# A change to a kernel

A Trainium2 kernel in raw Bass. Each change is traced through the code before it is run; then its result is given, and at the end why.

## The inputs

The reference program's inputs, by name, type and shape:

~~~text
L0_attn_x: float32 [8, 512, 128]
L0_attn_Wd_q_w: float32 [128, 64]
L0_attn_Wd_q_b: float32 [64]
L0_attn_Wu_q_w: float32 [64, 128]
L0_attn_Wu_q_b: float32 [128]
L0_attn_Wq_r_w: float32 [64, 128]
L0_attn_Wq_r_b: float32 [128]
L0_attn_Wk_r_w: float32 [128, 128]
L0_attn_Wk_r_b: float32 [128]
L0_attn_Wd_kv_w: float32 [128, 64]
L0_attn_Wd_kv_b: float32 [64]
L0_attn_Wu_k_w: float32 [64, 128]
L0_attn_Wu_k_b: float32 [128]
L0_attn_Wu_v_w: float32 [64, 128]
L0_attn_Wu_v_b: float32 [128]
L0_attn_Wo_w: float32 [128, 128]
L0_attn_Wo_b: float32 [128]
L0_ffn_W_r: float32 [128, 128]
L0_ffn_W_k: float32 [128, 128]
L0_ffn_W_v: float32 [128, 128]
L0_ffn_mu_r: float32 [128]
L0_ffn_mu_k: float32 [128]
~~~

## The kernel

This version passes the check below. Parts that the changes do not touch are left out, as marked.

~~~python
from contextlib import ExitStack
import concourse.bass as bass
import numpy as np
from concourse import mybir
F32 = mybir.dt.float32
BF16 = mybir.dt.bfloat16
ACT = mybir.ActivationFunctionType
ALU = mybir.AluOpType
AX_X = mybir.AxisListType.X
P = 128
B, S, D = 8, 512, 128
H = 16
HD = D // H
DL = 64
T = S // P
UNITS = 4
HPU = H // UNITS
STEPS = 8
# ... lines 19 to 23 left out
ROWS = 96
MAX_AT = ROWS
VW = 32
EPS = 1e-5
SCALE = 1.0 / float(H + DL + DL) ** 0.5
TWO_ONES = float(np.array([0x3F803F80], np.uint32).view(np.float32)[0])
DMA = 16
DOWN, KROPE, KROPE_ROT, OUT, FFN_R, FFN_K, FFN_V, IDENT = range(8)
UP, QROPE, QROPE_ROT = range(3)
UP_V = 1
B_DOWN, B_UQ, B_QR, B_QR_ROT, B_UK, B_KR, B_KR_ROT, MU_R, MU_K, OMU_R, OMU_K = range(11)
# ... lines 35 to 37 left out
def build(nc, x, w_sq_dram, w_lat_dram, cols_dram, rows_dram, trig_dram, ident_dram, out):
    x_view = x.rearrange("b (t p) c -> b p t c", p=P)
    out_view = out.rearrange("b (t p) c -> b p t c", p=P)
    with ExitStack() as ctx:
# ... lines 42 to 45 left out
        def sem(name):
            return ctx.enter_context(nc.semaphore(name))
        w_sq = sb("w_sq", [P, 8, P])
        w_lat = sb("w_lat", [P, 3, P])
        cols = sb("cols", [P, 11])
# ... lines 51 to 53 left out
        half = sb("half", [P, T])
        x_in = [sb(f"x_in{i}", [P, T, D]) for i in range(2)]
        stats = sb("stats", [P, T, 6])
        mean_var = sb("mean_var", [P, T, 2])
        var_eps = sb("var_eps", [P, T])
        rstd = sb("rstd", [P, T])
        xn = sb("xn", [P, T, D])
        xT = sb("xT", [P, 1 + S])
        latT = sb("latT", [P, S])
# ... lines 63 to 65 left out
        full = {n: sb(f"{n}_full", [P, S]) for n in "qk"}
# ... lines 67 to 70 left out
        vals = [sb(f"vals{i}", [P, T, H, VW]) for i in range(2)]
        probs = sb("probs", [P, STEPS, 2, S])
        neg_max = [sb(f"neg_max{i}", [P, HPU * T]) for i in range(2)]
        max_rest = sb("max_rest", [P, HPU * T])
        max_cols = sb("max_cols", [P, P], BF16)
        max_parts = max_cols[:, 0:COLS_MAX].rearrange("p (k c) -> p k c", k=3)
        zeros = sb("zeros", [P, HPU * T])
# ... lines 78 to 83 left out
        attnT = sb("attnT", [P, S])
        mix_a = {n: sb(f"mix_a_{n}", [P, S]) for n in "rk"}
        mix_b = {n: sb(f"mix_b_{n}", [P, S]) for n in "rk"}
        mixed = {n: sb(f"mixed_{n}", [P, S]) for n in "rk"}
        gate = sb("gate", [P, T, D])
        relu = sb("relu", [P, S])
        relu_sq = sb("relu_sq", [P, S])
        gated = sb("gated", [P, T, D])
        x_bias = sb("x_bias", [P, T, D])
        base = [sb(f"base{i}", [P, T, D]) for i in range(2)]
        y = sb("y", [P, T, D])
        ps_max = [psum(f"ps_max{i}", [P, 2, S]) for i in range(2)]
        ps_exp = [psum(f"ps_exp{g}", [P, S]) for g in range(2)]
# ... lines 97 to 109 stand in the diff
        mv_ready = sem("mv_ready")
        var_ready = sem("var_ready")
        rstd_ready = sem("rstd_ready")
        xn_ready = sem("xn_ready")
        JOBS = ("xT", "k_cos", "k_sin", "lat", "k_lin", "q_cos", "q_sin", "q_lin", "vals",
                "ffn_r", "ffn_k", "ffn_v", "out", "max")
        ready = {n: sem(f"{n}_ready") for n in JOBS}
        taken = {n: sem(f"{n}_taken") for n in JOBS}
        rot_ready = {n: sem(f"{n}_rot_ready") for n in "qk"}
        part0_ready = {n: sem(f"{n}_part0_ready") for n in "qk"}
# ... lines 120 to 159 left out
        def softmax_begun(c):
            return not (isinstance(c, int) and c < 0)
        def ended(b):
            return isinstance(b, int) and b == B
        def first(b):
            return isinstance(b, int) and b == 0
# ... lines 166 to 168 left out
        def _(sp):
# ... lines 170 to 173 left out
            def load_x(n, par):
                sp.dma_start(x_in[par][:, :, :], x_view[n]).then_inc(x_landed, DMA)
            def spill(name, n):
                copies_read = value(STACKS * DMA * n)
                sp.wait_ge(part2_ready[name], n + 1)
                if not (isinstance(n, int) and n == 0):
                    sp.wait_ge(stacked[name], copies_read)
                for part in range(3):
                    sp.dma_start(spills[name][part].rearrange("d h q -> h d q"),
                                 parts[name][:, part, :]).then_inc(spilled[name], DMA)
            def stack(name, n, par):
                scores_read = value(SPB * (n - 1))
                sp.wait_ge(spilled[name], 3 * DMA * (n + 1))
                if not (isinstance(n, int) and n < 2):
                    sp.wait_ge(scores_ready[1], scores_read)
                dst = (q_stack if name == "q" else k_stack)[par]
                at = 0
                for q_part, count in RUNS:
# ... lines 192 to 195 left out
                    sp.dma_start(dst[at:at + HD * count, :, :], src).then_inc(stacked[name], DMA)
                    at += HD * count
            def stack_max(unit, u, par, x_read=None):
                sp.wait_ge(taken["max"], unit + 1)
                if x_read is not None:
                    sp.wait_ge(x_bias_ready, x_read)
                sp.dma_start(q_stack[par][MAX_AT:MAX_AT + 3, HPU * u:HPU * (u + 1), :],
                             max_rows[u % 2][:, :]).then_inc(max_stacked[u % 2], DMA)
            def spill_pv(b, u):
                sp.wait_ge(pv_taken, UNITS * b + u + 1)
                if u == 0 and not first(b):
                    sp.wait_ge(pv_gathered, 2 * DMA * b)
                sp.dma_start(pv_spill[u].rearrange("j r q -> (j r) q"),
                             pv[u % 2][:, :]).then_inc(pv_spilled[u % 2], DMA)
            def gather(b):
                attn_read = value(b)
                for spilled_half in pv_spilled:
                    sp.wait_ge(spilled_half, UNITS // 2 * DMA * (b + 1))
                if not first(b):
                    sp.wait_ge(attn_ready, attn_read)
                strips = pv_spill.rearrange("u j r q -> (u j) r q")
                sp.dma_start(num[:, :], strips[:, 0:HD, :]).then_inc(pv_gathered, DMA)
                sp.dma_start(den[:, :], strips[:, HD:HD + 1, :].rearrange("h o (k q) -> h (o k) q", q=DCH)
                             ).then_inc(pv_gathered, DMA)
            def spread_inverse(b):
                sp.wait_ge(rden_ready, b + 1)
                sp.dma_start(rden_spill.rearrange("h (k q) -> (h k) q", q=DCH),
                             rden_c[:, :]).then_inc(rden_spilled, DMA)
                sp.wait_ge(rden_spilled, DMA * (b + 1))
                src = rden_spill.rearrange("(h o) q -> h o q", o=1).to_broadcast([H, HD, S])
                sp.dma_start(rden[:, :], src).then_inc(rden_spread, DMA)
            def store(b):
                sp.wait_ge(taken["out"], b + 1)
                sp.dma_start(out_view[b], y[:, :, :]).then_inc(stored, DMA)
            def body(b, par):
                for o, c, cpar, s in steps(b, par):
                    more = not last(b)
                    if o == 0 and more:
                        load_x(b + 1, 1 - par)
                    if o % STEPS == 3 and softmax_begun(c) and s >= STEPS:
                        spill_pv(c, s // STEPS - 1)
# ... lines 237 to 267 stand in the diff
            batches(sp, body)
            spill_pv(B - 1, UNITS - 1)
            gather(B - 1)
            spread_inverse(B - 1)
            store(B - 1)
            sp.wait_ge(stored, DMA * B)
        CONSTS = 6 * DMA
# ... lines 275 to 335 stand in the diff
                pe.wait_ge(*before)
                pe.wait_ge(max_parts_ready, unit + 1)
                nc.tensor.transpose(ps_misc_bf[:, 0:P], max_cols[:, :], ident_bf[:, :]).then_inc(ready["max"], 1)
            def out_projection(b, before):
# ... lines 340 to 346 stand in the diff
                if r == 0:
                    pe.wait_ge(stacked["k"], STACKS * DMA * (b + 1))
                    pe.wait_ge(stacked["q"], STACKS * DMA * (b + 1))
                if not (first(b) and r < 2):
                    pe.wait_ge(row_max, SPB * b + r - 1)
                for g in range(2):
                    head, qt = 2 * (r // T) + g, r % T
                    last_mm = mm(ps_max[r % 2][:, g, :], q_stack[par][0:ROWS, head, qt * P:(qt + 1) * P],
                                 k_stack[par][0:ROWS, head, :], start=True, stop=True)
                last_mm.then_inc(raw_scores, 1)
            def scores_for_exp(b, par, s, g):
                u, kt, pp = s // STEPS, s % STEPS // 2, s % 2
                if s % STEPS == 0 and g == 0:
                    pe.wait_ge(max_stacked[u % 2], DMA * (UNITS // 2 * b + u // 2 + 1))
                if not (first(b) and s < 1):
                    pe.wait_ge(probs_ready[g], SPB * b + s)
                head = HPU * u + 2 * pp + g
                mm(ps_exp[g][:, :], k_stack[par][:, head, kt * P:(kt + 1) * P],
                   q_stack[par][:, head, :], start=True, stop=True).then_inc(scores_ready[g], 1)
            def probs_values(b, par, u, kt):
                pe.wait_ge(probs_ready[1], SPB * b + STEPS * u + 2 * kt + 2)
                if kt == 0 and not (first(b) and u == 0):
                    pe.wait_ge(pv_taken, UNITS * b + u)
                for j in range(HPU):
                    last_mm = mm(ps_pv[VW * j:VW * (j + 1), :], vals[par][:, kt, HPU * u + j, :],
                                 probs[:, 2 * kt + j // 2, j % 2, :], start=kt == 0, stop=kt == T - 1)
                last_mm.then_inc(pv_done, 1)
# ... lines 374 to 379 left out
            def body(b, par):
                n, more = b + 1, not last(b)
                for o, c, cpar, s in steps(b, par):
                    if softmax_begun(c):
                        scores_for_exp(c, cpar, s, 0)
                    ahead(c, cpar, s)
                    if softmax_begun(c):
                        u = s // STEPS
                        if s % STEPS in (3, 5, 7):
                            probs_values(c, cpar, u, (s % STEPS - 3) // 2)
                        elif s % STEPS == 1 and s > 1:
# ... lines 391 to 440 stand in the diff
            k_lin(0)
            q_cos(0)
# ... lines 443 to 453 stand in the diff
        @block.scalar
        def _(act):
            activation = nc.scalar.activation
            def take_xT(n):
                act.wait_ge(ready["xT"], n + 1)
# ... lines 459 to 470 stand in the diff
                if not (isinstance(n, int) and n == 0):
                    act.wait_ge(stacked[name], STACKS * DMA * n)
                activation(parts[name][:, 0, :], full[name][:, :], ACT.Copy).then_inc(part0_ready[name], 1)
            def part1(name, n):
                act.wait_ge(rest_ready[name], n + 1)
                activation(parts[name][:, 1, :], rest[name][:, :], ACT.Copy).then_inc(part1_ready[name], 1)
            def take_max(b, u):
                act.wait_ge(ready["max"], UNITS * b + u + 1)
                if not (first(b) and u < 2):
                    act.wait_ge(max_stacked[u % 2], DMA * (UNITS // 2 * b + u // 2))
                activation(max_rows[u % 2][:, :], ps_misc_bf[0:COLS_MAX, 0:P], ACT.Copy).then_inc(taken["max"], 1)
            def take_ffn_r(n):
# ... lines 483 to 494 stand in the diff
                    if g == 0 and not (first(b) and s < STEPS):
                        act.wait_ge(pv_done, T * (UNITS * b + s // STEPS - 1) + s % STEPS // 2 + 1)
                    activation(probs[:, s % STEPS, g, :], ps_exp[g][:, :], ACT.Exp,
                               scale=SCALE).then_inc(probs_ready[g], 1)
            def take_pv(b, u):
                act.wait_ge(pv_done, T * (UNITS * b + u + 1))
                if not (first(b) and u < 2):
                    act.wait_ge(pv_spilled[u % 2], DMA * (UNITS // 2 * b + u // 2))
                activation(pv[u % 2][:, :], ps_pv[:, :], ACT.Copy).then_inc(pv_taken, 1)
            def body(b, par):
                n, more = b + 1, not last(b)
                for o, c, cpar, s in steps(b, par):
                    if softmax_begun(c):
                        softmax_exp(c, s)
                        if s % STEPS == 2 and s > 2:
# ... lines 510 to 536 stand in the diff
            part0("q", 0)
            part1("q", 0)
            take_ffn_r(0)
            take_ffn_k(0)
            batches(act, body)
            take_pv(B - 1, UNITS - 1)
        @block.vector
        def _(dve):
            vec = nc.vector
            def layer_norm_stats(n, par):
                dve.wait_ge(x_landed, DMA * (n + 1))
                for t in range(T):
                    last_op = vec.bn_stats(stats[:, t, :], x_in[par][:, t, :])
                last_op.then_inc(stats_ready, 1)
            def mean_variance(n):
                for t in range(T):
                    last_op = vec.bn_aggr(mean_var[:, t, :], stats[:, t, :])
                last_op.then_inc(mv_ready, 1)
                dve.wait_ge(mv_ready, n + 1)
                vec.tensor_scalar(var_eps[:, :], mean_var[:, :, 1], EPS, None, ALU.add).then_inc(var_ready, 1)
            def layer_norm(n, par):
                dve.wait_ge(rstd_ready, n + 1)
                if not (isinstance(n, int) and n == 0):
                    dve.wait_ge(ready["xT"], n)
                for t in range(T):
                    last_op = vec.tensor_scalar(xn[:, t, :], x_in[par][:, t, :], mean_var[:, t, 0:1],
                                                rstd[:, t:t + 1], ALU.subtract, ALU.mult)
                last_op.then_inc(xn_ready, 1)
            def rope_half(name, which, n):
                job = f"{name}_{which}"
                dve.wait_ge(ready[job], n + 1)
                if not (isinstance(n, int) and n == 0):
# ... lines 569 to 575 stand in the diff
                dve.wait_ge(ready[f"{name}_lin"], n + 1)
                dve.wait_ge(rot_ready[name], n + 1)
# ... lines 578 to 584 stand in the diff
                if not (isinstance(n, int) and n < 2):
# ... lines 586 to 592 stand in the diff
                dve.wait_ge(ready["ffn_v"], n + 1)
# ... lines 594 to 600 stand in the diff
                if not first(b):
                    dve.wait_ge(rden_spilled, DMA * b)
                vec.reciprocal(rden_c[:, :], den[:, :]).then_inc(rden_ready, 1)
            def normalise(b):
                dve.wait_ge(rden_spread, DMA * (b + 1))
                if not first(b):
                    dve.wait_ge(ready["out"], b)
                vec.tensor_tensor(attnT[:, :], num[:, :], rden[:, :], ALU.mult).then_inc(attn_ready, 1)
            def finish(b, par):
                dve.wait_ge(ready["out"], b + 1)
# ... lines 611 to 617 stand in the diff
                if c == 0 and not (first(b) and unit < 2):
                    dve.wait_ge(max_parts_ready, UNITS * b + unit - 1)
                pair, qt = c // T, c % T
                dst = neg_max[unit % 2][:, :].rearrange("p (h t) -> p h t", t=T)
                vec.tensor_reduce(dst[:, 2 * pair:2 * pair + 2, qt], ps_max[r % 2][:, :, :], AX_X, ALU.max,
                                  negate=True).then_inc(row_max, 1)
            def ahead(b, s):
                r = s + LEAD
                if r < SPB:
                    reduce_rows(b, r)
                elif not last(b):
                    reduce_rows(b + 1, r - SPB)
            def body(b, par):
                n, more = b + 1, not last(b)
                for o, c, cpar, s in steps(b, par):
                    if more and o == 3:
# ... lines 634 to 644 stand in the diff
                            layer_norm_stats(n, 1 - par)
                        if o == 3:
# ... lines 647 to 689 stand in the diff
            normalise(B - 1)
            finish(B - 1, 1)
        @block.gpsimd
        def _(pool):
            gp = nc.gpsimd
            def inverse_std(n):
                pool.wait_ge(var_ready, n + 1)
                gp.tensor_tensor(rstd[:, :], var_eps[:, :], half[:, :], ALU.pow).then_inc(rstd_ready, 1)
            def add_halves(name, n):
                pool.wait_ge(taken[f"{name}_sin"], n + 1)
                if not (isinstance(n, int) and n == 0):
                    pool.wait_ge(taken[f"{name}_lin"], n)
                gp.tensor_tensor(rot[name][:, :], rot_c[name][:, :], rot_s[name][:, :],
                                 ALU.add).then_inc(rot_ready[name], 1)
            def rest_after_part0(name, n):
                pool.wait_ge(part0_ready[name], n + 1)
                gp.tensor_tensor(rest[name][:, :], full[name][:, :], parts[name][:, 0, :],
                                 ALU.subtract).then_inc(rest_ready[name], 1)
            def part2(name, n):
                pool.wait_ge(part1_ready[name], n + 1)
                gp.tensor_tensor(parts[name][:, 2, :], rest[name][:, :], parts[name][:, 1, :],
                                 ALU.subtract).then_inc(part2_ready[name], 1)
            def split_max(unit, u):
                pool.wait_ge(row_max, STEPS * (unit + 1))
                if not (isinstance(unit, int) and unit == 0):
                    pool.wait_ge(ready["max"], unit)
                src = neg_max[u % 2]
                gp.tensor_tensor(max_parts[:, 0, :], src[:, :], zeros[:, :],
                                 ALU.add).then_inc(max_split, 1)
                pool.wait_ge(max_split, 3 * unit + 1)
                gp.tensor_tensor(max_rest[:, :], src[:, :], max_parts[:, 0, :],
                                 ALU.subtract).then_inc(max_split, 1)
                pool.wait_ge(max_split, 3 * unit + 2)
                gp.tensor_tensor(max_parts[:, 1, :], max_rest[:, :], zeros[:, :],
                                 ALU.add).then_inc(max_split, 1)
                pool.wait_ge(max_split, 3 * unit + 3)
                gp.tensor_tensor(max_parts[:, 2, :], max_rest[:, :], max_parts[:, 1, :],
                                 ALU.subtract).then_inc(max_parts_ready, 1)
            def mix(name, n):
                mu, omu = (MU_R, OMU_R) if name == "r" else (MU_K, OMU_K)
                gp.tensor_scalar(mix_a[name][:, :], xT[:, 1:1 + S], cols[:, mu:mu + 1], 0.0,
                                 ALU.mult, ALU.add)
                gp.tensor_scalar(mix_b[name][:, :], xT[:, 0:S], cols[:, omu:omu + 1], 0.0,
                                 ALU.mult, ALU.add).then_inc(mix_half, 1)
                pool.wait_ge(mix_half, 2 * n + (1 if name == "r" else 2))
                if not (isinstance(n, int) and n == 0):
                    pool.wait_ge(ready[f"ffn_{name}"], n)
                gp.tensor_tensor(mixed[name][:, :], mix_a[name][:, :], mix_b[name][:, :],
                                 ALU.add).then_inc(mixed_ready[name], 1)
            def square(n):
                pool.wait_ge(taken["ffn_k"], n + 1)
                if not (isinstance(n, int) and n == 0):
                    pool.wait_ge(ready["ffn_v"], n)
                gp.tensor_tensor(relu_sq[:, :], relu[:, :], relu[:, :], ALU.mult).then_inc(relu_sq_ready, 1)
            def residual(n, par):
                for t in range(T):
                    last_op = gp.tensor_tensor(x_bias[:, t, :], x_in[par][:, t, :], rows[:, 1, :], ALU.add)
                last_op.then_inc(x_bias_ready, 1)
            def add_gated(n, par):
                pool.wait_ge(taken["ffn_v"], n + 1)
                pool.wait_ge(x_bias_ready, n + 1)
                if not (isinstance(n, int) and n < 2):
                    pool.wait_ge(taken["out"], n - 1)
                gp.tensor_tensor(base[par][:, :, :], x_bias[:, :, :], gated[:, :, :],
                                 ALU.add).then_inc(base_ready, 1)
            def body(b, par):
                n, more = b + 1, not last(b)
                for o, c, cpar, s in steps(b, par):
                    if o % STEPS == 3 and not ended(b):
                        split_max(UNITS * b + o // STEPS, o // STEPS)
# ... lines 760 to 780 stand in the diff
                            add_gated(n, 1 - par)
# ... lines 782 to 795 stand in the diff
            add_halves("q", 0)
            rest_after_part0("q", 0)
            part2("q", 0)
            pool.wait_ge(omu_ready, 1)
            mix("r", 0)
            mix("k", 0)
            square(0)
            residual(0, 0)
            add_gated(0, 0)
            clear_stacks(1)
            batches(pool, body)
def kernel(**inputs):
# ... lines 808 to 814 left out
    w_sq = np.stack([
        np.concatenate([w("attn_Wd_q_w"), w("attn_Wd_kv_w")], axis=1),
        w("attn_Wk_r_w"), w("attn_Wk_r_w")[:, swap], w("attn_Wo_w"),
        w("ffn_W_r").T, w("ffn_W_k").T, w("ffn_W_v").T, np.eye(D, dtype=np.float32),
    ], axis=1)
    w_lat = np.stack([
        np.concatenate([w("attn_Wu_q_w"), w("attn_Wu_k_w")], axis=0),
        np.concatenate([w("attn_Wq_r_w"), w("attn_Wu_v_w")], axis=0),
        np.concatenate([w("attn_Wq_r_w")[:, swap], np.zeros((DL, D), np.float32)], axis=0),
    ], axis=1)
    cols = np.stack([
# ... lines 826 to 836 left out
    arrays = {
        "x_dram": g["attn_x"], "w_sq_dram": w_sq, "w_lat_dram": w_lat, "cols_dram": cols,
# ... lines 839 to 848 left out
~~~

## The check

Each version is built for the chip and then run in the instruction-level simulator with its race detector on. The run must end, and the outputs must be finite and agree with the reference within bounds. A version can fail by a data race, a semaphore race, a deadlock, NaN or inf, wrong values, a read of memory that it has not written, or a refusal by the build. The simulator fills memory that was never written with NaN and refuses most reads of bytes that still belong to an earlier tile.

## Change 1, to the kernel above

~~~diff
--- before.py
+++ after.py
@@ -97,13 +97,25 @@
         ps_pv = psum("ps_pv", [P, S])
         ps_misc = psum("ps_misc", [P, S])
         ps_misc_bf = ps_misc[:, :].bitcast(BF16)
-        ps_tok = ps_misc[:, :].rearrange("p (t c) -> p t c", t=T)
+        first_bank = {
+            "xT": ps_misc[:, :], "k_cos": ps_exp[0][:, :], "k_sin": ps_exp[1][:, :], "lat": ps_pv[:, :],
+            "k_lin": ps_max[0][:, 0, :], "q_cos": ps_max[0][:, 1, :], "q_sin": ps_max[1][:, 0, :],
+            "q_lin": ps_max[1][:, 1, :], "vals": ps_misc[:, :], "ffn_r": ps_exp[0][:, :],
+            "ffn_k": ps_exp[1][:, :], "ffn_v": ps_pv[:, :],
+        }
+        def bank(job, n):
+            return first_bank[job] if isinstance(n, int) and n == 0 else ps_misc[:, :]
+        def tok(job, n):
+            return bank(job, n).rearrange("p (t c) -> p t c", t=T)
         spills = {n: nc.dram_tensor(f"{n}_spill", (3, HD, H, S), BF16, kind="Internal").ap() for n in "qk"}
         pv_spill = nc.dram_tensor("pv_spill", (UNITS, HPU, VW, S), F32, kind="Internal").ap()
         rden_spill = nc.dram_tensor("rden_spill", (H, S), F32, kind="Internal").ap()
+        ident_in = sem("ident_in")
         consts_in = sem("consts_in")
         fills = sem("fills")
+        vals_filled = sem("vals_filled")
         cleared = sem("cleared")
+        halved = sem("halved")
         omu_ready = sem("omu_ready")
         x_landed = sem("x_landed")
         stats_ready = sem("stats_ready")
@@ -237,31 +249,31 @@
                     elif o == 11 and not first(b):
                         spill_pv(b - 1, UNITS - 1)
                         gather(b - 1)
-                    if o % STEPS == 5 and not ended(b):
+                    if o % STEPS == 6 and not ended(b):
                         stack_max(UNITS * b + o // STEPS, o // STEPS, par,
-                                  x_read=b + 1 if o == 29 else None)
+                                  x_read=b + 1 if o == 30 else None)
                     if more:
-                        if o == 15:
+                        if o == 18:
                             spill("k", b + 1)
-                        if o == 16:
+                        if o == 19:
                             stack("k", b + 1, 1 - par)
-                        if o == 21:
+                        if o == 23:
                             spill("q", b + 1)
-                        if o == 22:
                             stack("q", b + 1, 1 - par)
                     if not first(b) and not ended(b):
-                        if o == 15:
+                        if o == 16:
                             spread_inverse(b - 1)
-                        if o == 24:
+                        if o == 25:
                             store(b - 1)
             sp.dma_start(x_in[0][:, :, :], x_view[0]).then_inc(x_landed, DMA)
-            sp.dma_start(w_sq[:, :, :], w_sq_dram).then_inc(consts_in, DMA)
+            sp.dma_start(w_sq[:, IDENT, :], w_sq_dram[:, IDENT, :]).then_inc(ident_in, DMA)
+            sp.dma_start(w_sq[:, 0:IDENT, :], w_sq_dram[:, 0:IDENT, :]).then_inc(consts_in, DMA)
+            sp.dma_start(w_lat[:, :, :], w_lat_dram).then_inc(consts_in, DMA)
             sp.dma_start(cols[:, 0:9], cols_dram).then_inc(consts_in, DMA)
             sp.dma_start(trig[:, :, :], trig_dram).then_inc(consts_in, DMA)
-            sp.dma_start(w_lat[:, :, :], w_lat_dram).then_inc(consts_in, DMA)
             sp.dma_start(rows[:, :, :], rows_dram).then_inc(consts_in, DMA)
             sp.dma_start(ident_bf[:, :], ident_dram).then_inc(consts_in, DMA)
-            sp.wait_ge(fills, 3)
+            sp.wait_ge(cleared, 3)
             for name in "kq":
                 spill(name, 0)
                 stack(name, 0, 0)
@@ -275,61 +287,64 @@
         @block.tensor
         def _(pe):
             mm = nc.tensor.matmul
-            def project(job, w, rhs):
-                mm(ps_misc[:, :], w, rhs, start=True, stop=True).then_inc(ready[job], 1)
+            def project(job, n, w, rhs):
+                mm(bank(job, n), w, rhs, start=True, stop=True).then_inc(ready[job], 1)
             def transpose_x(n):
                 pe.wait_ge(xn_ready, n + 1)
                 if not (isinstance(n, int) and n == 0):
                     pe.wait_ge(taken["max"], UNITS * (n - 1) + 1)
                 for t in range(T):
-                    last_mm = nc.tensor.transpose(ps_tok[:, t, :], xn[:, t, :], w_sq[:, IDENT, :])
+                    last_mm = nc.tensor.transpose(tok("xT", n)[:, t, :], xn[:, t, :], w_sq[:, IDENT, :])
                 last_mm.then_inc(ready["xT"], 1)
+            def bank_free(job_before, n):
+                if not (isinstance(n, int) and n == 0):
+                    pe.wait_ge(taken[job_before], n + 1)
             def k_cos(n):
                 pe.wait_ge(taken["xT"], n + 1)
-                project("k_cos", w_sq[:, KROPE, :], xT[:, 1:1 + S])
+                project("k_cos", n, w_sq[:, KROPE, :], xT[:, 1:1 + S])
             def k_sin(n):
-                pe.wait_ge(taken["k_cos"], n + 1)
-                project("k_sin", w_sq[:, KROPE_ROT, :], xT[:, 1:1 + S])
+                bank_free("k_cos", n)
+                project("k_sin", n, w_sq[:, KROPE_ROT, :], xT[:, 1:1 + S])
             def latents(n):
-                pe.wait_ge(taken["k_sin"], n + 1)
-                project("lat", w_sq[:, DOWN, :], xT[:, 1:1 + S])
-            def k_lin(n):
+                bank_free("k_sin", n)
+                project("lat", n, w_sq[:, DOWN, :], xT[:, 1:1 + S])
+            def k_lin(n, after_max=False):
                 pe.wait_ge(taken["lat"], n + 1)
-                project("k_lin", w_lat[DL:P, UP, :], latT[DL:P, :])
+                if after_max:
+                    pe.wait_ge(taken["max"], UNITS * (n - 1) + 2)
+                project("k_lin", n, w_lat[DL:P, UP, :], latT[DL:P, :])
             def q_cos(n):
-                if isinstance(n, int) and n == 0:
-                    pe.wait_ge(taken["k_lin"], 1)
-                else:
-                    pe.wait_ge(taken["max"], UNITS * (n - 1) + 2)
-                project("q_cos", w_lat[0:DL, QROPE, :], latT[0:DL, :])
+                bank_free("k_lin", n)
+                project("q_cos", n, w_lat[0:DL, QROPE, :], latT[0:DL, :])
             def q_sin(n):
-                pe.wait_ge(taken["q_cos"], n + 1)
-                project("q_sin", w_lat[0:DL, QROPE_ROT, :], latT[0:DL, :])
+                bank_free("q_cos", n)
+                project("q_sin", n, w_lat[0:DL, QROPE_ROT, :], latT[0:DL, :])
             def q_lin(n):
-                pe.wait_ge(taken["q_sin"], n + 1)
-                project("q_lin", w_lat[0:DL, UP, :], latT[0:DL, :])
-            def values(n):
-                pe.wait_ge(taken["q_lin"], n + 1)
-                for t in range(T):
-                    last_mm = mm(ps_tok[:, t, :], latT[DL:P, t * P:(t + 1) * P], w_lat[DL:P, UP_V, :],
+                bank_free("q_sin", n)
+                project("q_lin", n, w_lat[0:DL, UP, :], latT[0:DL, :])
+            def values(n, after_max=False):
+                if after_max:
+                    pe.wait_ge(taken["max"], UNITS * (n - 1) + 3)
+                for t in range(T):
+                    last_mm = mm(tok("vals", n)[:, t, :], latT[DL:P, t * P:(t + 1) * P], w_lat[DL:P, UP_V, :],
                                  start=True, stop=True)
                 last_mm.then_inc(ready["vals"], 1)
             def ffn_r(n, before):
                 pe.wait_ge(*before)
                 pe.wait_ge(mixed_ready["r"], n + 1)
                 for t in range(T):
-                    last_mm = mm(ps_tok[:, t, :], mixed["r"][:, t * P:(t + 1) * P], w_sq[:, FFN_R, :],
+                    last_mm = mm(tok("ffn_r", n)[:, t, :], mixed["r"][:, t * P:(t + 1) * P], w_sq[:, FFN_R, :],
                                  start=True, stop=True)
                 last_mm.then_inc(ready["ffn_r"], 1)
             def ffn_k(n):
-                pe.wait_ge(taken["ffn_r"], n + 1)
+                bank_free("ffn_r", n)
                 pe.wait_ge(mixed_ready["k"], n + 1)
-                project("ffn_k", w_sq[:, FFN_K, :], mixed["k"][:, :])
+                project("ffn_k", n, w_sq[:, FFN_K, :], mixed["k"][:, :])
             def ffn_v(n, before):
                 pe.wait_ge(*before)
                 pe.wait_ge(relu_sq_ready, n + 1)
                 for t in range(T):
-                    last_mm = mm(ps_tok[:, t, :], relu_sq[:, t * P:(t + 1) * P], w_sq[:, FFN_V, :],
+                    last_mm = mm(tok("ffn_v", n)[:, t, :], relu_sq[:, t * P:(t + 1) * P], w_sq[:, FFN_V, :],
                                  start=True, stop=True)
                 last_mm.then_inc(ready["ffn_v"], 1)
             def transpose_max(unit, before):
@@ -340,7 +355,7 @@
                 pe.wait_ge(*before)
                 pe.wait_ge(attn_ready, b + 1)
                 for t in range(T):
-                    last_mm = mm(ps_tok[:, t, :], attnT[:, t * P:(t + 1) * P], w_sq[:, OUT, :],
+                    last_mm = mm(ps_misc[:, t * P:(t + 1) * P], attnT[:, t * P:(t + 1) * P], w_sq[:, OUT, :],
                                  start=True, stop=True)
                 last_mm.then_inc(ready["out"], 1)
             def scores_for_max(b, par, r):
@@ -391,50 +406,52 @@
                             probs_values(c, cpar, u - 1, T - 1)
                         elif s == 1 and not first(c):
                             probs_values(c - 1, 1 - cpar, UNITS - 1, T - 1)
+                    if not ended(b):
+                        jobs(b, n, more, o)
+                    if softmax_begun(c):
                         scores_for_exp(c, cpar, s, 1)
-                    if ended(b):
-                        continue
-                    if o == 5:
-                        transpose_max(UNITS * b, (taken["ffn_v"], b + 1))
-                    if o == 13:
-                        transpose_max(UNITS * b + 1, (taken["k_lin"], n + 1) if more
-                                      else (taken["max"], UNITS * b + 1))
-                    if o == 21:
-                        transpose_max(UNITS * b + 2, (taken["vals"], n + 1) if more
-                                      else (taken["max"], UNITS * b + 2))
-                    if o == 22 and not first(b):
-                        out_projection(b - 1, (taken["max"], UNITS * b + 3))
-                    if o == 29:
-                        transpose_max(UNITS * b + 3, (taken["ffn_k"], n + 1) if more
-                                      else (taken["out"], b))
-                    if more:
-                        if o == 5:
-                            transpose_x(n)
-                        if o == 7:
-                            k_cos(n)
-                        if o == 9:
-                            k_sin(n)
-                        if o == 10:
-                            latents(n)
-                        if o == 12:
-                            k_lin(n)
-                        if o == 14:
-                            q_cos(n)
-                        if o == 16:
-                            q_sin(n)
-                        if o == 18:
-                            q_lin(n)
-                        if o == 20:
-                            values(n)
-                        if o == 24:
-                            ffn_r(n, (taken["max"], UNITS * b + 3) if first(b) else (taken["out"], b))
-                        if o == 26:
-                            ffn_k(n)
-                        if o == 30:
-                            ffn_v(n, (taken["max"], UNITS * b + 4))
+            def jobs(b, n, more, o):
+                if o == 6:
+                    transpose_max(UNITS * b, (taken["ffn_v"], b + 1))
+                if o == 14:
+                    transpose_max(UNITS * b + 1, (taken["lat"], n + 1) if more
+                                  else (taken["max"], UNITS * b + 1))
+                if o == 22:
+                    transpose_max(UNITS * b + 2, (taken["q_lin"], n + 1) if more
+                                  else (taken["max"], UNITS * b + 2))
+                if o == 24 and not first(b):
+                    out_projection(b - 1, (taken["vals"], n + 1) if more else (taken["max"], UNITS * b + 3))
+                if o == 30:
+                    transpose_max(UNITS * b + 3, (taken["ffn_k"], n + 1) if more
+                                  else (taken["out"], b))
+                if more:
+                    if o == 6:
+                        transpose_x(n)
+                    if o == 8:
+                        k_cos(n)
+                    if o == 10:
+                        k_sin(n)
+                    if o == 12:
+                        latents(n)
+                    if o == 14:
+                        k_lin(n, True)
+                    if o == 16:
+                        q_cos(n)
+                    if o == 18:
+                        q_sin(n)
+                    if o == 20:
+                        q_lin(n)
+                    if o == 22:
+                        values(n, True)
+                    if o == 26:
+                        ffn_r(n, (taken["vals"], n + 1) if first(b) else (taken["out"], b))
+                    if o == 28:
+                        ffn_k(n)
+                    if o == 30:
+                        ffn_v(n, (taken["max"], UNITS * b + 4))
+            pe.wait_ge(ident_in, DMA)
+            transpose_x(0)
             pe.wait_ge(consts_in, CONSTS)
-            pe.wait_ge(fills, 3)
-            transpose_x(0)
             k_cos(0)
             k_sin(0)
             latents(0)
@@ -443,11 +460,12 @@
             q_sin(0)
             q_lin(0)
             values(0)
-            ffn_r(0, (taken["vals"], 1))
+            ffn_r(0, (taken["k_cos"], 1))
             ffn_k(0)
             for r in range(LEAD - STEPS):
                 scores_for_max(0, 0, r)
-            ffn_v(0, (taken["ffn_k"], 1))
+            pe.wait_ge(halved, 1)
+            ffn_v(0, (taken["lat"], 1))
             batches(pe, body)
             probs_values(B - 1, 1, UNITS - 1, T - 1)
             out_projection(B - 1, (taken["max"], UNITS * B))
@@ -459,12 +477,12 @@
                 if not (isinstance(n, int) and n == 0):
                     act.wait_ge(ready["lat"], n)
                     act.wait_ge(mixed_ready["k"], n)
-                activation(xT[:, 1:1 + S], ps_misc[:, :], ACT.Copy).then_inc(taken["xT"], 1)
+                activation(xT[:, 1:1 + S], bank("xT", n), ACT.Copy).then_inc(taken["xT"], 1)
             def take_latents(n):
                 act.wait_ge(ready["lat"], n + 1)
                 if not (isinstance(n, int) and n == 0):
                     act.wait_ge(ready["vals"], n)
-                activation(latT[:, :], ps_misc[:, :], ACT.Identity,
+                activation(latT[:, :], bank("lat", n), ACT.Identity,
                            bias=cols[:, B_DOWN:B_DOWN + 1]).then_inc(taken["lat"], 1)
             def part0(name, n):
                 act.wait_ge(taken[f"{name}_lin"], n + 1)
@@ -483,12 +501,12 @@
                 act.wait_ge(ready["ffn_r"], n + 1)
                 if not (isinstance(n, int) and n == 0):
                     act.wait_ge(taken["ffn_v"], n)
-                activation(gate[:, :, :], ps_tok, ACT.Tanh, scale=0.5).then_inc(taken["ffn_r"], 1)
+                activation(gate[:, :, :], tok("ffn_r", n), ACT.Tanh, scale=0.5).then_inc(taken["ffn_r"], 1)
             def take_ffn_k(n):
                 act.wait_ge(ready["ffn_k"], n + 1)
                 if not (isinstance(n, int) and n == 0):
                     act.wait_ge(relu_sq_ready, n)
-                activation(relu[:, :], ps_misc[:, :], ACT.Relu).then_inc(taken["ffn_k"], 1)
+                activation(relu[:, :], bank("ffn_k", n), ACT.Relu).then_inc(taken["ffn_k"], 1)
             def softmax_exp(b, s):
                 for g in range(2):
                     act.wait_ge(scores_ready[g], SPB * b + s + 1)
@@ -510,27 +528,28 @@
                             take_pv(c, s // STEPS - 1)
                         elif s == 2 and not first(c):
                             take_pv(c - 1, UNITS - 1)
-                    if o % STEPS == 5 and not ended(b):
+                    if o % STEPS == 6 and not ended(b):
                         take_max(b, o // STEPS)
                     if more:
-                        if o == 5:
+                        if o == 6:
                             take_xT(n)
-                        if o == 10:
+                        if o == 12:
                             take_latents(n)
-                        if o == 13:
+                        if o == 15:
                             part0("k", n)
-                        if o == 14:
+                        if o == 17:
                             part1("k", n)
-                        if o == 19:
+                        if o == 21:
                             part0("q", n)
-                        if o == 20:
+                        if o == 22:
                             part1("q", n)
-                        if o == 24:
+                        if o == 26:
                             take_ffn_r(n)
-                        if o == 26:
+                        if o == 28:
                             take_ffn_k(n)
+            act.wait_ge(fills, 1)
+            take_xT(0)
             act.wait_ge(consts_in, CONSTS)
-            take_xT(0)
             take_latents(0)
             part0("k", 0)
             part1("k", 0)
@@ -569,7 +588,7 @@
                     dve.wait_ge(rot_ready[name], n)
                 bias = {"q_cos": B_QR, "q_sin": B_QR_ROT, "k_cos": B_KR, "k_sin": B_KR_ROT}[job]
                 dst = (rot_c if which == "cos" else rot_s)[name]
-                vec.scalar_tensor_tensor(dst[:, :], ps_misc[:, :], cols[:, bias:bias + 1],
+                vec.scalar_tensor_tensor(dst[:, :], bank(job, n), cols[:, bias:bias + 1],
                                          trig[:, 0 if which == "cos" else 1, :],
                                          ALU.add, ALU.mult).then_inc(taken[job], 1)
             def add_linear(name, n):
@@ -578,7 +597,7 @@
                 if not (isinstance(n, int) and n == 0):
                     dve.wait_ge(rest_ready[name], n)
                 bias = B_UQ if name == "q" else B_UK
-                vec.scalar_tensor_tensor(full[name][:, :], ps_misc[:, :], cols[:, bias:bias + 1],
+                vec.scalar_tensor_tensor(full[name][:, :], bank(f"{name}_lin", n), cols[:, bias:bias + 1],
                                          rot[name][:, :], ALU.add, ALU.add).then_inc(taken[f"{name}_lin"], 1)
             def take_values(n, par):
                 dve.wait_ge(ready["vals"], n + 1)
@@ -586,7 +605,7 @@
                     dve.wait_ge(pv_done, T * UNITS * (n - 1))
                 for t in range(T):
                     last_op = vec.tensor_tensor(vals[par][:, t, :, 0:HD],
-                                                ps_tok[:, t, :].rearrange("p (h d) -> p h d", d=HD),
+                                                tok("vals", n)[:, t, :].rearrange("p (h d) -> p h d", d=HD),
                                                 rows[:, 0, :].rearrange("p (h d) -> p h d", d=HD), ALU.add)
                 last_op.then_inc(taken["vals"], 1)
             def take_ffn_v(n):
@@ -594,7 +613,7 @@
                 dve.wait_ge(taken["ffn_r"], n + 1)
                 if not (isinstance(n, int) and n == 0):
                     dve.wait_ge(base_ready, n)
-                vec.scalar_tensor_tensor(gated[:, :, :], gate[:, :, :], 1.0, ps_tok,
+                vec.scalar_tensor_tensor(gated[:, :, :], gate[:, :, :], 1.0, tok("ffn_v", n),
                                          ALU.add, ALU.mult).then_inc(taken["ffn_v"], 1)
             def invert(b):
                 dve.wait_ge(pv_gathered, 2 * DMA * (b + 1))
@@ -611,7 +630,7 @@
                 dve.wait_ge(base_ready, b + 1)
                 if not first(b):
                     dve.wait_ge(stored, DMA * b)
-                vec.tensor_tensor(y[:, :, :], ps_tok, base[par][:, :, :], ALU.add).then_inc(taken["out"], 1)
+                vec.tensor_tensor(y[:, :, :], ps_misc[:, :].rearrange("p (t c) -> p t c", t=T), base[par][:, :, :], ALU.add).then_inc(taken["out"], 1)
             def reduce_rows(b, r):
                 unit, c = r // STEPS, r % STEPS
                 dve.wait_ge(raw_scores, SPB * b + r + 1)
@@ -634,11 +653,11 @@
                         dve.wait_ge(stats_ready, n + 1)
                     ahead(c, s)
                     if not first(b) and not ended(b):
-                        if o == 14:
+                        if o == 15:
                             invert(b - 1)
-                        if o == 21:
+                        if o == 23:
                             normalise(b - 1)
-                        if o == 22:
+                        if o == 24:
                             finish(b - 1, 1 - par)
                     if more:
                         if o == 2:
@@ -647,43 +666,45 @@
                             mean_variance(n)
                         if o == 4:
                             layer_norm(n, 1 - par)
-                        if o == 7:
+                        if o == 8:
                             rope_half("k", "cos", n)
-                        if o == 9:
+                        if o == 10:
                             rope_half("k", "sin", n)
-                        if o == 12:
+                        if o == 14:
                             add_linear("k", n)
-                        if o == 14:
+                        if o == 16:
                             rope_half("q", "cos", n)
-                        if o == 16:
+                        if o == 18:
                             rope_half("q", "sin", n)
-                        if o == 18:
+                        if o == 20:
                             add_linear("q", n)
-                        if o == 20:
+                        if o == 22:
                             take_values(n, 1 - par)
                         if o == 30:
                             take_ffn_v(n)
-            for buf in vals:
-                vec.memset(buf[:, :, :, :], 1.0)
             vec.memset(half[:, :], -0.5)
             vec.memset(xT[:, 0:1], 0.0).then_inc(fills, 1)
-            dve.wait_ge(consts_in, CONSTS)
-            vec.tensor_scalar(cols[:, OMU_R:OMU_K + 1], cols[:, MU_R:MU_K + 1], -1.0, 1.0,
-                              ALU.mult, ALU.add).then_inc(omu_ready, 1)
-            vec.tensor_scalar(w_sq[:, FFN_V, :], w_sq[:, FFN_V, :], 0.5, None, ALU.mult).then_inc(fills, 1)
             layer_norm_stats(0, 0)
             dve.wait_ge(stats_ready, 1)
             mean_variance(0)
             layer_norm(0, 0)
+            vec.memset(vals[0][:, :, :, :], 1.0).then_inc(vals_filled, 1)
+            dve.wait_ge(consts_in, CONSTS)
             rope_half("k", "cos", 0)
             rope_half("k", "sin", 0)
+            vec.tensor_scalar(cols[:, OMU_R:OMU_K + 1], cols[:, MU_R:MU_K + 1], -1.0, 1.0,
+                              ALU.mult, ALU.add).then_inc(omu_ready, 1)
+            vec.tensor_scalar(w_sq[:, FFN_V, :], w_sq[:, FFN_V, :], 0.5, None, ALU.mult).then_inc(halved, 1)
             add_linear("k", 0)
             rope_half("q", "cos", 0)
             rope_half("q", "sin", 0)
             add_linear("q", 0)
+            dve.wait_ge(vals_filled, 1)
             take_values(0, 0)
+            vec.memset(vals[1][:, :, :, :], 1.0).then_inc(vals_filled, 1)
             for r in range(LEAD - STEPS):
                 reduce_rows(0, r)
+            dve.wait_ge(vals_filled, 2)
             take_ffn_v(0)
             batches(dve, body)
             invert(B - 1)
@@ -760,21 +781,21 @@
                     if more:
                         if o == 3:
                             inverse_std(n)
-                        if o == 9:
+                        if o == 10:
                             add_halves("k", n)
-                        if o == 13:
+                        if o == 15:
                             rest_after_part0("k", n)
-                        if o == 14:
+                        if o == 17:
                             part2("k", n)
+                        if o == 18:
+                            add_halves("q", n)
+                        if o == 21:
+                            rest_after_part0("q", n)
+                        if o == 22:
+                            part2("q", n)
                             mix("r", n)
-                        if o == 16:
-                            add_halves("q", n)
                             mix("k", n)
-                        if o == 19:
-                            rest_after_part0("q", n)
-                        if o == 20:
-                            part2("q", n)
-                        if o == 26:
+                        if o == 28:
                             square(n)
                             residual(n, 1 - par)
                         if o == 30:
@@ -782,14 +803,14 @@
             def clear_stacks(par):
                 gp.memset(q_stack[par][:, :, :].bitcast(F32), 0.0)
                 gp.memset(k_stack[par][:, :, :].bitcast(F32), 0.0).then_inc(cleared, 1)
-                pool.wait_ge(cleared, 2 * par + 1)
+                pool.wait_ge(cleared, 2 * par + 2)
                 gp.memset(k_stack[par][MAX_AT:P, :, :].bitcast(F32), TWO_ONES).then_inc(cleared, 1)
-                pool.wait_ge(cleared, 2 * par + 2)
+                pool.wait_ge(cleared, 2 * par + 3)
+            gp.memset(max_cols[:, :], 0.0)
+            gp.memset(zeros[:, :], 0.0).then_inc(cleared, 1)
+            pool.wait_ge(fills, 1)
+            inverse_std(0)
             clear_stacks(0)
-            gp.memset(max_cols[:, :], 0.0)
-            gp.memset(zeros[:, :], 0.0).then_inc(fills, 1)
-            pool.wait_ge(fills, 3)
-            inverse_std(0)
             add_halves("k", 0)
             rest_after_part0("k", 0)
             part2("k", 0)
~~~

### Trace

1. The diff in order.
- Constants: `first_bank`, `bank`, `tok` give the batch-0 jobs `ps_exp`, `ps_max`, `ps_pv` and `ps_misc`. New semaphores are `ident_in`, `vals_filled`, `halved`.
- SP: `stack_max` moves to o%8==6, and spills, stacks, `spread_inverse` and `store` move later. Identity gets its own DMA, and the spills wait `cleared` 3.
- PE helpers: `bank_free` waits only for n>0. `k_lin` and `values` gain waits on `taken["max"]`. `out_projection` writes `ps_misc` by slices.
- PE body: `jobs(...)` now stands between `scores_for_exp(..., 0)` and `scores_for_exp(..., 1)`, with new step numbers.
- PE prologue: waits on `ident_in`, `halved`, `taken["k_cos"]` and `taken["lat"]`.
- ACT: reads follow `bank`/`tok`, `take_max` moves to o%8==6, and the prologue waits `fills` 1.
- DVE: reads follow `bank`/`tok`, steps move, and the fills and constant work are reordered.
- Pool: steps move, and the `cleared` counts are renumbered.

2. Do the constant counts agree? `consts_in` gets w_sq 0:7, w_lat, cols, trig, rows, ident_bf: six DMAs, equal to `CONSTS = 6 * DMA`. `ident_in` gets one DMA, and `pe.wait_ge(ident_in, DMA)` is its full count. The Trainium skill's DMA page warns about several DMAs sharing one semaphore, but every consumer waits for the whole 96, so the total suffices.

3. Do the fill counts agree? On Pool, `zeros` makes `cleared` 1. `clear_stacks(0)` makes it 2, waits 2, makes it 3, waits 3. With par 1 it makes 4, waits 4, makes 5, waits 5. SP's 3 therefore covers both memsets and the TWO_ONES rows. `half` and `xT[:, 0:1]` precede `fills` 1, which Pool awaits before `inverse_std(0)`. The scaled FFN_V is awaited through `halved`, and `vals[0]` through `vals_filled` 1 before `take_values(0, 0)`.

4. Are the prologue banks freed before reuse? One [P, S] fp32 tile is 2048 bytes, one bank, so `ps_max[0][:, 0, :]` and `[:, 1, :]` are two banks. k_cos in `ps_exp[0]` is freed for ffn_r by `(taken["k_cos"], 1)`. ffn_k in `ps_exp[1]` has no direct wait on k_sin. It waits `mixed_ready["k"]`, and Pool reaches `mix("k", 0)` only after `add_halves("k", 0)` waited `taken["k_sin"]` 1. lat in `ps_pv` is freed by `(taken["lat"], 1)`. xT in `ps_misc` is freed for vals by `k_cos(0)`, which waits `taken["xT"]`.

5. Do softmax writes then collide with prologue readers? `scores_for_max` 0 and 1 overwrite the k_lin, q_cos, q_sin and q_lin banks. They wait `stacked["k"]` and `stacked["q"]`, which descend from `taken["k_lin"]` and `taken["q_lin"]`, so the DVE reads are over. The first `scores_for_exp` waits `max_stacked`, descended from `take_max`, which stands after both FFN reads in ACT's FIFO. The first `ps_pv` use follows `transpose_max(0, (taken["ffn_v"], 1))`. These accesses are ordered.

6. Does the shared `ps_misc` chain still hand over in the loop? For b=0, n=1: unit 0's transpose, xT, k_cos, k_sin, lat, unit 1's transpose on `taken["lat"]` 2, then k_lin on `taken["max"]` 2. Later, unit 2's transpose waits `taken["q_lin"]` 2, values waits `taken["max"]` 3, out_projection for later b waits `taken["vals"]`, ffn_r waits taken vals or out. For unit 0's transpose of batch 0 the awaited `taken["ffn_v"]` 1 covers DVE's earlier `take_values(0)`, and each later predecessor's reader is named, so the bank has one owner at a time. What remains is whether each wait can be met.

7. Which step does the softmax work in? The definition of `steps` is left out. `last_mm` for the previous batch's final unit is at s==1, its `take_pv` at s==2, and its `spill_pv` on SP at o==11. Row reduction starts with LEAD-STEPS prologue rows and continues at `s + LEAD`. Both agree with s = o-8, so o=14 in batch 0 has c=0, s=6. In any later batch `softmax_begun` is true at every step.

8. Can `k_lin(1, True)` at o=14 be satisfied? PE issues, in order:
- `scores_for_exp(0, cpar, 6, 0)`;
- `jobs`: `transpose_max(1, (taken["lat"], 2))`, then `k_lin`, whose `pe.wait_ge(taken["max"], UNITS * (n - 1) + 2)` is a wait for 2;
- only afterwards `scores_for_exp(0, cpar, 6, 1)`, whose completion takes `scores_ready[1]` from 6 to 7.

The only increment of `taken["max"]` is in ACT's `take_max`. At o=14 ACT runs `softmax_exp(c, s)` first. Its loop does g=0, then g=1 with `act.wait_ge(scores_ready[g], SPB * b + s + 1)`, a wait for 7. `if o % STEPS == 6 and not ended(b): take_max(b, o // STEPS)` follows it.

9. Does anything break that circle? `taken["max"]` is 1 after o=6, and ACT has no earlier `take_max(0, 1)`. `scores_ready[1]` is raised only by PE's g=1 matmul, which stands behind the blocked wait in the same stream. The page on TensorE allows LDWEIGHTS to be pulled ahead, while MATMULs keep program order, so no reordering helps. PE waits for ACT and ACT waits for PE. Before the change the g=1 matmul was issued ahead of all the jobs, so ACT could reach `take_max`.

10. Does an earlier step stop first? At o=6 of batch 0, c is negative under the lag of step 7, so ACT runs no exp and `transpose_x(1)` gets its `taken["max"]` 1. At o=8, 10 and 12 the awaited jobs were taken in earlier steps, or by DVE, which does not need this step's g=1. Should the lag be other than 8, o=6 of batch 1 has the same circle: `transpose_x(2)` waits `taken["max"]` 5 before g=1 is issued, while ACT needs g=1 first.

11. Weighing: fills, constant counts and prologue bank reuse close, and no race precedes the loop on the printed lines. The circle between `taken["max"]` and `scores_ready[1]` holds on every schedule, first expected at o=14 of batch 0. The forecast is a run that never ends.

Verdict before the run: it deadlocks (chance of passing: 3 in 100).

### Result

The version deadlocked.

~~~text
DeadlockException: Deadlock detected!
simulate(): machine quiescent with 41 timeline(s) still parked — deadlock:
  core 0 I-2097: parked on SemWait { wait: SyncWait { sync_type: semaphore, id: 168, ant_name: Some("scores_ready1"), wait_mode: sem_ge_imm, wait_value: Some(7), wait_reg: None }, receive_overhead_ns: 8 }
  core 0 I-3270: parked on SemWait { wait: SyncWait { sync_type: semaphore, id: 117, ant_name: Some("k_lin_ready"), wait_mode: sem_ge_imm, wait_value: Some(2), wait_reg: None }, receive_overhead_ns: 11 }
  core 0 I-3905: parked on SemWait { wait: SyncWait { sync_type: semaphore, id: 144, ant_name: Some("k_part0_ready"), wait_mode: sem_ge_imm, wait_value: Some(2), wait_reg: None }, receive_overhead_ns: 35 }
  core 0 I-479: parked on SemWait { wait: SyncWait { sync_type: semaphore, id: 140, ant_name: Some("max_taken"), wait_mode: sem_ge_imm, wait_value: Some(2), wait_reg: None }, receive_overhead_ns: 29 }
[cut]
~~~

## Trying a fix

Step 8 found this circle, and step 9 showed that nothing breaks it. I-2097 waits for `scores_ready1` 7, the wait of `softmax_exp(0, 6)`; I-479 waits for `max_taken` 2, in `k_lin(1, True)`. `take_max` belongs between the two exps, matching the new PE order.

~~~diff
--- before.py
+++ after.py
@@ -508,6 +508,6 @@
                     act.wait_ge(relu_sq_ready, n)
                 activation(relu[:, :], bank("ffn_k", n), ACT.Relu).then_inc(taken["ffn_k"], 1)
-            def softmax_exp(b, s):
-                for g in range(2):
+            def softmax_exp(b, s, groups):
+                for g in groups:
                     act.wait_ge(scores_ready[g], SPB * b + s + 1)
                     if g == 0 and not (first(b) and s < STEPS):
@@ -524,11 +524,13 @@
                 for o, c, cpar, s in steps(b, par):
                     if softmax_begun(c):
-                        softmax_exp(c, s)
+                        softmax_exp(c, s, (0,))
+                    if o % STEPS == 6 and not ended(b):
+                        take_max(b, o // STEPS)
+                    if softmax_begun(c):
+                        softmax_exp(c, s, (1,))
                         if s % STEPS == 2 and s > 2:
                             take_pv(c, s // STEPS - 1)
                         elif s == 2 and not first(c):
                             take_pv(c - 1, UNITS - 1)
-                    if o % STEPS == 6 and not ended(b):
-                        take_max(b, o // STEPS)
                     if more:
                         if o == 6:
~~~

After the g=0 exp, ACT needs only `transpose_max`, which PE issues before any job of that step that waits for `taken["max"]`. `take_max` then releases the job and the g=1 scores follow. The same order serves o=6, 22 and 30. All counts stay the same, and `take_max` still runs when no softmax has begun. The remaining risk is a later race or circle hidden so far, or one resting on the left-out `steps` and LEAD; passing is likely. Chance of passing: 83 in 100.

The patched version passed the check.

The pass confirms that the circle is gone and that no later race or circle hid behind it in the simulator; the patched version was not run on a chip. The patch cures the fault, keeps `jobs` between the score matmuls, and gives up ACT's freedom to run the g=1 exp before `take_max`. Issuing the g=1 scores before `jobs` on PE was another place, at the price of that part of the change. Two readings need correction. "I-479 waits for `max_taken` 2, in `k_lin(1, True)`" is not certain: no engine is named, and SP's `stack_max` for unit 1 waits for the same value. "ACT needs only `transpose_max`" leaves out the wait of `take_max` for `max_stacked[u % 2]` when not `first(b) and u < 2`; that asks for an earlier unit's DMA. The forecast said that part of its risk rested on the left-out `steps` and LEAD.

## Why change 1 failed

The rule comes from the code: two streams deadlock when each waits for an increment that stands behind the other's wait. The Trainium skill's PSUM page adds strict FIFO on ScalarE and MATMULs in program order on TensorE, so neither stream can step past its wait. Before the change both score matmuls were issued ahead of the jobs, which let ACT reach `take_max`. A chip would hang too; not run.

The trace in hindsight. The forecast was right, by the right cause; steps 8 and 9 decided it and hold. Step 7 uses the name `last_mm` loosely: the call at s==1 is `probs_values(c - 1, 1 - cpar, UNITS - 1, T - 1)`. The step rested on the left-out `steps` and inferred s = o-8; the awaited value 7 settles s=6 for the parked exp. The circles at later o%8==6 steps were not reached in the failing run; the patched version ran past them. Its pass supports the closures of fills, constants and prologue banks, in the simulator only.

To carry over. When waiting jobs are moved between two halves of a step that another engine consumes in order, check whether that engine produces the awaited signal only after consuming the second half.
